# A change to a kernel

A Trainium2 kernel in Tile. Each change is traced through the code before it is run; then its result is given, and at the end why.

## The inputs

From the reference program:

~~~python
kernel_name = 'mk_adj_resnorm_d2_adj_64_6da680'
def setup_inputs(seed: int = 0):
    np.random.seed(seed)
    _w = jnp.asarray
    def _rec_inputs():
        import jax
        import jax.numpy as jnp
        _gk = jax.random.key(seed)
        x = -9.806e-05 + 1 * jax.random.normal(jax.random.fold_in(_gk, 1), (4096, 64), jnp.float32)
        _a = jax.random.bernoulli(jax.random.fold_in(_gk, 2), 0.00390625, (4096, 4096))
        _af = _a.astype(jnp.float32)
        adj = _af
        return x, adj
    x, adj = _rec_inputs()
    def _L0_gnn_setup():
        import jax, jax.numpy as jnp
        import numpy as np
        N, D_IN, D_OUT = (8192, 64, 64)
        MAX_NEIGH = 100
        DECAY = 0.5
        key = jax.random.key(seed)
        k1, k2, k3, k4 = jax.random.split(key, 4)
        stdv = 1.0 / np.sqrt(D_OUT)
        inputs = {'input': jax.random.normal(k1, (N, D_IN), dtype=jnp.float32), 'adj': jax.random.randint(k2, (N, N), 0, 2).astype(jnp.float32), 'weight': jax.random.uniform(k3, (D_IN, D_OUT), minval=-stdv, maxval=stdv, dtype=jnp.float32), 'bias': jax.random.uniform(k4, (D_OUT,), minval=-stdv, maxval=stdv, dtype=jnp.float32)}
        return inputs
    _L0_gnn_all = _L0_gnn_setup()
    _L0_gnn_in = {k: v for k, v in _L0_gnn_all.items() if k in ('weight', 'bias', )}
    del _L0_gnn_all
    def _L1_gnn_setup():
        import jax, jax.numpy as jnp
        import numpy as np
        N, D_IN, D_OUT = (16384, 64, 64)
        AVG_DEG = 32.0
        L2_EPS = 1e-12
        key = jax.random.key(seed)
        kx, ka, kw, kb = jax.random.split(key, 4)
        X = jax.random.normal(kx, (N, D_IN), dtype=jnp.float32)
        adj = (jax.random.uniform(ka, (N, N)) < AVG_DEG / N).astype(jnp.float32)
        bound = 1.0 / np.sqrt(2 * D_IN)
        W = jax.random.uniform(kw, (2 * D_IN, D_OUT), dtype=jnp.float32, minval=-bound, maxval=bound)
        b = jax.random.uniform(kb, (D_OUT,), dtype=jnp.float32, minval=-bound, maxval=bound)
        return {'X': X, 'adj': adj, 'W': W, 'b': b}
    _L1_gnn_all = _L1_gnn_setup()
    _L1_gnn_in = {k: v for k, v in _L1_gnn_all.items() if k in ('W', 'b', )}
    del _L1_gnn_all
    return {
        "x": x,
        "adj": adj,
        "L0_gnn_weight": _L0_gnn_in["weight"],
        "L0_gnn_bias": _L0_gnn_in["bias"],
        "L1_gnn_W": _L1_gnn_in["W"],
        "L1_gnn_b": _L1_gnn_in["b"],
    }
~~~

## The kernel

This version passes the check below.

~~~python
from collections import defaultdict
from contextlib import ExitStack
import concourse.bass as bass
import concourse.tile as tile
from concourse import mybir
from concourse.bass import ts
from concourse._compat import with_exitstack
F32 = mybir.dt.float32
BF16 = mybir.dt.bfloat16
FP16 = mybir.dt.float16
F8 = mybir.dt.float8e4
I16 = mybir.dt.int16
I32 = mybir.dt.int32
AF = mybir.ActivationFunctionType
ALU = mybir.AluOpType
AX = mybir.AxisListType
PE = mybir.EngineType.PE
ACT = mybir.EngineType.Activation
DVE = mybir.EngineType.DVE
POOL = mybir.EngineType.Pool
SP = mybir.EngineType.SP
P = 128
R = 512
TB = R // P
KB = 4
H = P // 2
MAX_NEIGH = 100
STEP = 128.0
W_EXP = 127 - MAX_NEIGH
LO = 2048.0
LN_EPS = 1e-5
L2_EPS = 1e-12
QUOTA = 4
KEPT = 4
@with_exitstack
def adj_resnorm_kernel(
    ctx: ExitStack,
    tc: tile.TileContext,
    x: bass.AP,
    x_pairs: bass.AP,
    adjT: bass.AP,
    w0: bass.AP,
    b0: bass.AP,
    w1: bass.AP,
    b1: bass.AP,
    out: bass.AP,
):
    nc = tc.nc
    D = w0.shape[0]
    NG, NK = adjT.shape[0], adjT.shape[1]
    NB = NK * KB
    NH = 2 * NB
    NS = NG * NK
    PSUM = bass.MemoryType.PSUM
    const = ctx.enter_context(tc.tile_pool(name="const", bufs=1))
    a16p = ctx.enter_context(tc.tile_pool(name="a16", bufs=23))
    a8p = ctx.enter_context(tc.tile_pool(name="a8", bufs=KEPT * (NK - KEPT)))
    wp = ctx.enter_context(tc.tile_pool(name="wp", bufs=2))
    epi = ctx.enter_context(tc.tile_pool(name="epi", bufs=2))
    one = ctx.enter_context(tc.tile_pool(name="one", bufs=3))
    small = ctx.enter_context(tc.tile_pool(name="small", bufs=2))
    ps_v = ctx.enter_context(tc.tile_pool(name="ps_v", bufs=2, space=PSUM))
    ps_a = ctx.enter_context(tc.tile_pool(name="ps_a", bufs=1, space=PSUM))
    ps_m = ctx.enter_context(tc.tile_pool(name="ps_m", bufs=2, space=PSUM))
    ctx.enter_context(tc.manual_schedule(engines={PE, ACT, DVE, POOL, SP}))
    chunks = []
    for g in range(NG):
        n = 1 if g == 0 else 2 if g < 4 else 4
        chunks += [[(g, k) for k in range(k0, k0 - n, -1)] for k0 in range(NK - 1, -1, -n)]
    steps = [s for c in chunks for s in c]
    when = {s: i for i, s in enumerate(steps)}
    A = [[None] * NK for _ in range(NG)]
    loads = iter(steps)
    def load_next(n=1, pieces=1):
        for _ in range(n):
            s = next(loads, None)
            if s is None:
                return
            g, k = s
            a = a16p.tile([P, KB, R], BF16, tag="a16", name=f"a16_{g}_{k}")
            for h in range(pieces):
                qs = slice(h * KB // pieces, (h + 1) * KB // pieces)
                nc.gpsimd.dma_start(out=a[:, qs, :], in_=adjT[g, k][:, qs, :])
            A[g][k] = a
    x1 = const.tile([P, NB, D], F32, name="x1")
    xhl = const.tile([P, NB, 2 * D], FP16, name="xhl")
    x1hl = const.tile([P, NB, 2 * D], FP16, name="x1hl")
    c1 = const.tile([P, NB, D], F32, name="c1")
    xp = c1
    def load_xp(k):
        nc.gpsimd.dma_start(out=xp[:, ts(k, KB), :], in_=x_pairs[:, ts(k, KB), :])
    def load_x(g):
        nc.gpsimd.dma_start(out=x1[:, ts(g, TB), :], in_=x[:, ts(g, TB), :])
    load_next(1, pieces=2)
    dist = epi.tile([P, P], I32, tag="hT", name="dist")
    nc.gpsimd.iota(dist, [[1, P]], base=0, channel_multiplier=-1)
    of_p = epi.tile([P, P], I32, tag="y", name="of_p")
    nc.gpsimd.iota(of_p, [[2, KB], [2 * KB, 16], [1, 2]], base=0, channel_multiplier=-1)
    of_m = epi.tile([P, P], I32, tag="z", name="of_m")
    nc.gpsimd.iota(of_m, [[4, 2], [1, 2], [2 * KB, 16], [2, 2]], base=0, channel_multiplier=-1)
    for k in range(NK - 1, 0, -2):
        load_xp(k)
        load_xp(k - 1)
        load_next()
    idle = epi.tile([P, R], BF16, tag="near", name="idle")
    nc.vector.memset(idle, 0.0)
    PW = 2 * NK - 2
    pick = const.tile([P, PW + 32], BF16, name="pick")
    nc.vector.memset(pick, 0.0)
    nc.vector.memset(pick[0:H, PW : PW + 1], 1.0)
    nc.vector.memset(pick[H:P, PW + 1 : PW + 2], 1.0)
    ones = const.tile([P, 1], BF16, name="ones")
    nc.vector.memset(ones, 1.0)
    zero = const.tile([P, 1], F32, name="zero")
    nc.vector.memset(zero, 0.0)
    eps_ln = const.tile([P, 1], F32, name="eps_ln")
    nc.vector.memset(eps_ln, LN_EPS)
    tri = const.tile([P, H], BF16, name="tri")
    ident = const.tile([P, P], F32, name="ident")
    nc.vector.tensor_scalar(ident, dist, 0.0, None, ALU.is_equal)
    for c in range(2):
        rows = slice(c * H, (c + 1) * H)
        nc.vector.tensor_scalar(tri[rows], dist[rows, rows], 0.0, -STEP, ALU.is_lt, ALU.mult)
        nc.vector.scalar_tensor_tensor(
            tri[rows], ident[rows, rows], STEP * MAX_NEIGH, tri[rows], ALU.mult, ALU.add
        )
    mine = const.tile([P, 2 * NK, H], BF16, name="mine")
    for q in range(KB):
        rows = slice(q * 32, (q + 1) * 32)
        one_hot = ident[rows, q * 32 : q * 32 + 2 * NK].unsqueeze(2).to_broadcast([32, 2 * NK, H])
        if q % 2:
            nc.scalar.mul(mine[rows], one_hot, STEP)
        else:
            nc.vector.tensor_scalar(mine[rows], one_hot, STEP, None, ALU.mult)
    has = epi.tile([P, P], BF16, tag="sq", name="has")
    nc.vector.tensor_scalar(has, of_p, 0.0, None, ALU.is_equal)
    past = epi.tile([P, P], BF16, tag="hT", name="past")
    nc.vector.tensor_scalar(past, of_m, 0.0, None, ALU.is_lt)
    pf = ps_m.tile([P, P], F32, tag="m", name="pf")
    nc.tensor.matmul(pf, lhsT=has[0:NH, :], rhs=past[0:NH, :], start=True, stop=True)
    further = const.tile([P, P], BF16, name="further")
    nc.vector.tensor_copy(further, pf)
    most = const.tile([P, 1], F32, name="most")
    nc.vector.memset(most, MAX_NEIGH)
    less = const.tile([P, 1], F32, name="less")
    nc.vector.memset(less, -STEP * MAX_NEIGH)
    w0_sb = const.tile([P, D], F32, name="w0_sb")
    wn_sb = const.tile([P, D], F32, name="wn_sb")
    w1_sb = const.tile([D + 1, 2 * D], F32, name="w1_sb")
    b0_sb = const.tile([P, D], F32, name="b0_sb")
    part = {}
    deg = const.tile([P, NB], F32, name="deg")
    least = const.tile([P, NB], F32, name="least")
    x1T = const.tile([D + 1, R], F32, name="x1T")
    nc.vector.memset(x1T[D : D + 1, :], 1.0)
    def load_weights():
        nc.sync.dma_start(out=w0_sb[0:D, :], in_=w0)
        nc.sync.dma_start(out=w0_sb[D:P, :], in_=w0)
        nc.sync.dma_start(out=b0_sb, in_=b0.partition_broadcast(P))
        nc.sync.dma_start(out=w1_sb[0:D, 0:D], in_=w1[0:D, :])
        nc.sync.dma_start(out=w1_sb[0:D, D : 2 * D], in_=w1[D : 2 * D, :])
        nc.sync.dma_start(out=w1_sb[D : D + 1, 0:D], in_=b1[None, :])
        nc.sync.dma_start(out=wn_sb[0:D, :], in_=w1[D : 2 * D, :])
        nc.sync.dma_start(out=wn_sb[D:P, :], in_=w1[D : 2 * D, :])
    xrs = {}
    def split_x(k):
        bs = ts(k, KB)
        nc.scalar.copy(xhl[:, bs, 0:D], xp[:, bs, :])
        xrs[k] = epi.tile([P, KB, D], F32, tag="z", name=f"xr_{k}")
        nc.gpsimd.tensor_tensor(xrs[k], xp[:, bs, :], xhl[:, bs, 0:D], ALU.subtract)
    def split_x_low(k):
        nc.vector.tensor_scalar(xhl[:, ts(k, KB), D : 2 * D], xrs[k], LO, None, ALU.mult)
    def prepare():
        nc.vector.tensor_scalar(w0_sb[0:D, :], w0_sb[0:D, :], 2.0**W_EXP, None, ALU.mult)
        nc.vector.tensor_scalar(w0_sb[D:P, :], w0_sb[D:P, :], 2.0**W_EXP / LO, None, ALU.mult)
        nc.vector.memset(w1_sb[D : D + 1, D : 2 * D], 0.0)
    def prepare_last():
        nc.vector.tensor_scalar(wn_sb[D:P, :], wn_sb[D:P, :], 1.0 / LO, None, ALU.mult)
    def add_b0(g):
        xs = x1[:, ts(g, TB), :]
        nc.gpsimd.tensor_tensor(xs, xs, b0_sb.unsqueeze(1).to_broadcast([P, TB, D]), ALU.add)
    cnt = {}
    cs = {}
    near = {}
    def count(g, k, first, last):
        if first:
            cnt[g] = ps_m.tile([P, R], F32, tag="m", name=f"cnt_{g}_{k}")
        for q in range(KB):
            nc.tensor.matmul(
                cnt[g][q * 32 : (q + 1) * 32, :],
                lhsT=pick[:, PW - 2 * k : PW - 2 * k + 32],
                rhs=A[g][k][:, q, :],
                start=first,
                stop=last,
            )
        if last:
            new = one.tile([P, R], BF16, tag="cs", name=f"cs_{g}_{k}")
            if g in cs:
                nc.vector.tensor_tensor(new, cnt[g], cs[g], ALU.add)
            else:
                nc.vector.tensor_copy(new, cnt[g])
            cs[g] = new
    def spread(g, k):
        pr = ps_m.tile([P, R], F32, tag="m", name=f"rep_{g}_{k}")
        nc.tensor.matmul(pr, lhsT=further, rhs=cs[g], start=True, stop=True)
        near[g] = epi.tile([P, R], BF16, tag="near", name=f"near_{g}_{k}")
        nc.scalar.activation(near[g], pr, AF.Relu, bias=most, scale=-1.0)
    halves = [slice(0, H), slice(H, P)]
    def weigh(g, k, nr):
        w = wp.tile([P, KB, R], I16, tag="w", name=f"w_{g}_{k}")
        v = [ps_v.tile([P, 2, R], F32, tag="v", name=f"v_{g}_{k}_{i}") for i in range(2)]
        for i in range(2):
            for r in range(2):
                for c in range(2):
                    nc.tensor.matmul(
                        v[i][halves[c], r, :],
                        lhsT=tri[halves[r], :],
                        rhs=A[g][k][halves[r], 2 * i + c, :],
                        start=True,
                        stop=False,
                    )
        for i in range(2):
            for r in range(2):
                rows = slice((2 * i + r) * 32, (2 * i + r + 1) * 32)
                nc.tensor.matmul(
                    v[i][:, r, :],
                    lhsT=mine[rows, 2 * k : 2 * k + 2, :],
                    rhs=nr[rows, :],
                    start=False,
                    stop=True,
                )
        nc.scalar.activation(w[:, 0:2, :], v[0], AF.Relu, bias=less)
        nc.vector.tensor_scalar(w[:, 2:4, :], v[1], -STEP * MAX_NEIGH, 0.0, ALU.add, ALU.max)
        return w
    acc0 = {}
    def gather(g, k, w):
        if k == NK - 1:
            acc0[g] = ps_a.tile([P, R], F32, tag="acc0", name=f"acc0_{g}")
        for q in range(KB):
            b = k * KB + q
            nc.tensor.matmul(
                acc0[g],
                lhsT=xhl[:, b, :],
                rhs=w[:, q, :].bitcast(BF16),
                start=(k, q) == (NK - 1, 0),
                stop=(k, q) == (0, KB - 1),
            )
    def second(acc, g, b, first, last):
        nc.tensor.matmul(acc, lhsT=x1hl[:, b, :], rhs=A[g][b // KB][:, b % KB, :], start=first, stop=last)
    to_keep = [(g, k, h) for g in range(KEPT) for k in range(NK - 1, KEPT - 1, -1) for h in range(2)]
    kept = {}
    def keep_next():
        if not to_keep:
            return
        g, k, h = to_keep.pop(0)
        if h == 0:
            kept[g, k] = a8p.tile([P, KB, R], F8, tag="a8", name=f"a8_{g}_{k}")
        qs = slice(h * KB // 2, (h + 1) * KB // 2)
        nc.scalar.copy(kept[g, k][:, qs, :], A[g][k][:, qs, :], saturate=False)
        if h == 1:
            A[g][k] = kept[g, k]
    jobs = [(0, 0, 2), (1, 0, 2), (2, 0, 2), (3, 0, 3), (2, 2, 4), (0, 2, 4), (1, 2, 4)]
    jobs += [(g, 0, g) for g in range(4, NG - 1)]
    have = {g: 0 for g in range(NG)}
    acc1 = {}
    todo = [(g, b, b == k0 * KB, b == k1 * KB - 1) for g, k0, k1 in jobs for b in range(k0 * KB, k1 * KB)]
    def ready(i, g, b):
        k = b // KB
        return i >= NK * (k + 1) + 7 and i >= when[g, k]
    def evict_part(g):
        acc = acc1.pop(g)
        if g in part:
            nc.vector.tensor_tensor(part[g], acc, part[g], ALU.add)
        else:
            part[g] = const.tile([P, R], F32, name=f"part_{g}")
            nc.vector.tensor_copy(part[g], acc)
    def some_sums(i, n):
        done = None
        while n and todo and done is None and ready(i, todo[0][0], todo[0][1]):
            g, b, first, last = todo.pop(0)
            if first:
                acc1[g] = ps_a.tile([P, R], F32, tag="acc1", name=f"acc_part_{g}_{b}")
            second(acc1[g], g, b, first, last)
            have[g] = b // KB + 1
            n -= 1
            if last:
                done = g
        return done
    ep = {}
    def root_a(v, eps, name):
        s = small.tile([P, v.shape[1]], F32, tag="s", name=f"s_{name}")
        nc.scalar.activation(s, v, AF.Sqrt, bias=eps)
        return s
    def root_b(s, v, eps, name):
        q = small.tile([P, v.shape[1]], F32, tag="q", name=f"q_{name}")
        nc.vector.tensor_tensor(q, s, s, ALU.mult)
        nc.vector.scalar_tensor_tensor(q, q, eps, v, ALU.add, ALU.add)
        r = small.tile([P, v.shape[1]], F32, tag="r", name=f"r_{name}")
        nc.vector.reciprocal(q, q)
        nc.vector.scalar_tensor_tensor(r, s, 2.0, q, ALU.mult, ALU.mult)
        return r
    def moments(y, name):
        n = y.shape[1]
        st = small.tile([P, n, 6], F32, tag="st", name=f"st_{name}")
        mv = small.tile([P, n, 2], F32, tag="mv", name=f"mv_{name}")
        for t in range(n):
            nc.vector.bn_stats(st[:, t, :], y[:, t, :])
        for t in range(n):
            nc.vector.bn_aggr(mv[:, t, :], st[:, t, :])
        return mv
    def first_hT(g):
        ep["hT", g] = epi.tile([P, R], F32, tag="hT", name=f"hT0_{g}")
        nc.scalar.copy(ep["hT", g], acc0[g])
    def first_pz(g):
        pz = ep["pz", g] = ps_m.tile([P, TB, D + 1], F32, tag="m", name=f"pz0_{g}")
        for t in range(TB):
            nc.tensor.matmul(pz[:, t, 0:D], lhsT=ep["hT", g][:, ts(t, P)], rhs=w0_sb, start=True, stop=True)
        for t in range(TB):
            nc.tensor.matmul(pz[:, t, D : D + 1], lhsT=cs[g][:, ts(t, P)], rhs=ones, start=True, stop=True)
    def first_y(g):
        pz = ep["pz", g]
        y = ep["y", g] = epi.tile([P, TB, D], F32, tag="y", name=f"y0_{g}")
        nc.vector.tensor_tensor(y, pz[:, :, 0:D], x1[:, ts(g, TB), :], ALU.add)
        nc.vector.tensor_scalar(deg[:, ts(g, TB)], pz[:, :, D], 1.0, 1.0, ALU.add, ALU.max)
    def first_mv(g):
        ep["mv", g] = moments(ep["y", g], f"l0_{g}")
    def first_least(g):
        m = least[:, ts(g, TB)]
        nc.vector.tensor_scalar(m, deg[:, ts(g, TB)], L2_EPS, None, ALU.mult)
        nc.vector.tensor_tensor(m, m, m, ALU.mult)
    def first_s(g):
        ep["s", g] = root_a(ep["mv", g][:, :, 1], eps_ln, f"l0_{g}")
    def first_r(g):
        ep["r", g] = root_b(ep["s", g], ep["mv", g][:, :, 1], eps_ln, f"l0_{g}")
    def first_x1(g):
        mv, y, r = ep["mv", g], ep["y", g], ep["r", g]
        for t in range(TB):
            nc.vector.tensor_scalar(
                x1[:, g * TB + t, :], y[:, t, :], mv[:, t, 0:1], r[:, t : t + 1], ALU.subtract, ALU.mult
            )
    def first_hi(g):
        nc.scalar.copy(x1hl[:, ts(g, TB), 0:D], x1[:, ts(g, TB), :])
    def first_xl(g):
        xl = ep["xl", g] = epi.tile([P, TB, D], F32, tag="z", name=f"xl_{g}")
        nc.vector.tensor_tensor(xl, x1[:, ts(g, TB), :], x1hl[:, ts(g, TB), 0:D], ALU.subtract)
    def first_lo(g):
        nc.scalar.mul(x1hl[:, ts(g, TB), D : 2 * D], ep["xl", g], LO)
    def first_px(g):
        px = ep["px", g] = ps_m.tile([D, R], F32, tag="m", name=f"px_{g}")
        for t in range(TB):
            nc.tensor.transpose(px[:, ts(t, P)], x1[:, g * TB + t, :], ident)
    def first_x1T(g):
        nc.scalar.copy(x1T[0:D, :], ep["px", g])
    def first_pu(g):
        pu = ep["pu", g] = ps_m.tile([P, TB, 2 * D], F32, tag="m", name=f"pu_{g}")
        for t in range(TB):
            nc.tensor.matmul(pu[:, t, :], lhsT=x1T[:, ts(t, P)], rhs=w1_sb, start=True, stop=True)
    def first_c1(g):
        pu = ep["pu", g]
        t1 = epi.tile([P, TB, D], F32, tag="sq", name=f"t1_{g}")
        nc.vector.tensor_tensor(t1, pu[:, :, 0:D], deg[:, ts(g, TB)].unsqueeze(2).to_broadcast([P, TB, D]), ALU.mult)
        nc.vector.tensor_tensor(c1[:, ts(g, TB), :], pu[:, :, D : 2 * D], t1, ALU.add)
    hooks = defaultdict(list)
    def at(i, engine, fn, *args):
        hooks[i, engine].append((fn, args))
    def run(i, engine):
        for fn, args in hooks.pop((i, engine), []):
            fn(*args)
    for k in range(NK):
        i = when[0, k]
        at(i, POOL, split_x, k)
        at(i, DVE, split_x_low, k)
    at(NK - 2, DVE, prepare)
    at(2 * NK + 2, DVE, prepare_last)
    for g in range(NG):
        at(g, POOL, load_x, g)
        at(NK + g, POOL, add_b0, g)
    for g in range(NG - 1):
        i = NK * (g + 1)
        at(i + 1, ACT, first_hT, g)
        at(i + 1, PE, first_pz, g)
        at(i + 2, DVE, first_y, g)
        at(i + 3, DVE, first_mv, g)
        at(i + 4, ACT, first_s, g)
        at(i + 4, DVE, first_r, g)
        at(i + 5, DVE, first_x1, g)
        at(i + 5, DVE, first_least, g)
        at(i + 6, ACT, first_hi, g)
        at(i + 6, DVE, first_xl, g)
        at(i + 6, PE, first_px, g)
        at(i + 7, ACT, first_lo, g)
        at(i + 7, ACT, first_x1T, g)
        at(i + 7, PE, first_pu, g)
        at(i + 8, DVE, first_c1, g)
    pi = ps_m.tile([P, R], F32, tag="m", name="pi")
    for i in range(12):
        nc.tensor.matmul(pi, lhsT=idle[:, 0:P], rhs=idle, start=True, stop=True)
    count(0, NK - 1, True, True)
    nc.vector.memset(w0_sb, 0.0)
    load_weights()
    spread(0, NK - 1)
    held = None
    for c, chunk in enumerate(chunks):
        ahead = chunks[c + 1] if c + 1 < len(chunks) else []
        n, m = len(chunk), len(ahead)
        shares = [ahead[i * m // n : (i + 1) * m // n] for i in range(n)]
        for i in range(0, n - 1, 2):
            shares[i : i + 2] = [shares[i] + shares[i + 1], []]
        nr = near[chunk[0][0]]
        for (g, k), share in zip(chunk, shares):
            i = when[g, k]
            run(i, ACT)
            run(i, POOL)
            load_next()
            for s in share:
                count(*s, s == ahead[0], s == ahead[-1])
            w = weigh(g, k, nr)
            done = some_sums(i, QUOTA)
            if share and share[-1] == ahead[-1]:
                spread(*ahead[-1])
            if i >= NK:
                keep_next()
            if held is not None:
                gather(*held)
            held = (g, k, w)
            run(i, PE)
            run(i, DVE)
            if done is not None:
                evict_part(done)
    assert not todo
    L = NG - 1
    acc = {}
    def own(g, k0, k1):
        for b in range(k0 * KB, k1 * KB):
            second(acc[g], g, b, b == have[g] * KB, b == NB - 1)
    def last_hT(g):
        ep["hT", g] = epi.tile([P, R], F32, tag="hT", name=f"hT1_{g}")
        if g in part:
            nc.vector.tensor_tensor(ep["hT", g], acc[g], part[g], ALU.add)
        else:
            nc.scalar.copy(ep["hT", g], acc[g])
    def blocks(u):
        return slice(u[0] * TB, (u[-1] + 1) * TB)
    def last_pz(u):
        pz = ep["pz1", u] = ps_m.tile([P, len(u) * TB, D], F32, tag="m", name=f"pz1_{u[0]}")
        for t in range(len(u) * TB):
            h = ep["hT", u[t // TB]]
            nc.tensor.matmul(pz[:, t, :], lhsT=h[:, ts(t % TB, P)], rhs=wn_sb, start=True, stop=True)
    def last_z(u):
        n = len(u) * TB
        z = ep["z", u] = epi.tile([P, n, D], F32, tag="z", name=f"z_{u[0]}")
        nc.vector.tensor_tensor(z, ep["pz1", u], c1[:, blocks(u), :], ALU.add)
        nc.scalar.activation(z, z, AF.Relu)
        sq = ep["sq", u] = epi.tile([P, n, D], F32, tag="sq", name=f"sq_{u[0]}")
        nc.scalar.activation(sq, z, AF.Square)
    def last_ss(u):
        ss = ep["ss", u] = small.tile([P, len(u) * TB], F32, tag="ss", name=f"ss_{u[0]}")
        nc.vector.tensor_reduce(ss, ep["sq", u], AX.X, ALU.add)
        nc.vector.tensor_tensor(ss, ss, least[:, blocks(u)], ALU.max)
        ep["sn", u] = root_a(ss, zero, f"n_{u[0]}")
    def last_y(u, engine):
        n = len(u) * TB
        rn = root_b(ep["sn", u], ep["ss", u], zero, f"n_{u[0]}")
        y = ep["y1", u] = epi.tile([P, n, D], F32, tag="y", name=f"y1_{u[0]}")
        nc.vector.tensor_tensor(y, ep["z", u], rn.unsqueeze(2).to_broadcast([P, n, D]), ALU.mult)
        for h, g in enumerate(u):
            ys = y[:, ts(h, TB), :]
            engine.tensor_tensor(ys, ys, x1[:, ts(g, TB), :], ALU.add)
    def last_mv(u):
        ep["mv1", u] = moments(ep["y1", u], f"l1_{u[0]}")
        ep["s1", u] = root_a(ep["mv1", u][:, :, 1], eps_ln, f"l1_{u[0]}")
    def last_off(u):
        n = len(u) * TB
        mv = ep["mv1", u]
        r = ep["r1", u] = root_b(ep["s1", u], mv[:, :, 1], eps_ln, f"l1_{u[0]}")
        off = ep["off", u] = small.tile([P, n], F32, tag="off", name=f"off_{u[0]}")
        nc.vector.scalar_tensor_tensor(off, mv[:, :, 0], -1.0, r, ALU.mult, ALU.mult)
        ep["o", u] = wp.tile([P, n, D], F32, tag="w", name=f"o_{u[0]}")
    def last_o(u, t0, t1, on_dve=False):
        y, mv, r, off, o = (ep[n, u] for n in ("y1", "mv1", "r1", "off", "o"))
        for t in range(t0, t1):
            if on_dve:
                nc.vector.tensor_scalar(
                    o[:, t, :], y[:, t, :], mv[:, t, 0:1], r[:, t : t + 1], ALU.subtract, ALU.mult
                )
            else:
                nc.scalar.activation(
                    o[:, t, :], y[:, t, :], AF.Identity, bias=off[:, t : t + 1], scale=r[:, t : t + 1]
                )
    def store(u):
        for h, g in enumerate(u):
            nc.sync.dma_start(out=out[g], in_=ep["o", u][:, ts(h, TB), :])
    gather(*held)
    run(NS, DVE)
    first_hT(L)
    va = ps_v.tile([P, 2, R], F32, tag="v", name="va")
    vb = ps_v.tile([P, 2, R], F32, tag="v", name="vb")
    acc.update({0: va[:, 0, :], 1: vb[:, 0, :], 4: va[:, 1, :], 5: vb[:, 1, :]})
    for g, tag in ((2, "acc0"), (3, "acc1")):
        acc[g] = ps_a.tile([P, R], F32, tag=tag, name=f"acc_right_{g}")
    own(0, have[0], have[0] + 1)
    first_pz(L)
    first_y(L)
    first_mv(L)
    first_s(L)
    first_r(L)
    first_x1(L)
    first_hi(L)
    first_xl(L)
    first_lo(L)
    first_least(L)
    own(0, have[0] + 1, L)
    own(1, have[1], L)
    first_px(L)
    first_x1T(L)
    own(0, L, NG)
    last_hT(0)
    own(1, L, NG)
    last_hT(1)
    first_pu(L)
    first_c1(L)
    units = [(0, 1), (2, 3), (4, 5), (6,), (7,)]
    for i, u in enumerate(units):
        prev = units[i - 1] if 0 < i < len(units) - 1 else None
        new = units[i + 1] if i + 1 < len(units) else ()
        for g in new:
            if g > 5:
                acc[g] = ps_a.tile([P, R], F32, tag=f"acc{g % 2}", name=f"acc_right_{g}")
        mid = min(have[new[0]] + 2, NG) if new and i else None
        if mid:
            own(new[0], have[new[0]], mid)
        last_pz(u)
        for g in new:
            own(g, mid if mid and g == new[0] else have[g], NG)
        last_z(u)
        if prev:
            last_off(prev)
            last_o(prev, 0, 2)
        last_ss(u)
        last_y(u, nc.gpsimd if len(u) > 1 else nc.vector)
        if prev:
            last_o(prev, 2, len(prev) * TB)
            store(prev)
        if new == units[-1]:
            last_mv(u)
            last_off(u)
            last_o(u, 0, TB)
            store(u)
            last_hT(L)
            continue
        if new:
            last_hT(new[0])
        last_mv(u)
        for g in new[1:]:
            last_hT(g)
    u = units[-1]
    last_off(u)
    last_o(u, 0, TB // 2)
    last_o(u, TB // 2, TB, on_dve=True)
    store(u)
_INS = ["x", "x_pairs", "adjT", "L0_gnn_weight", "L0_gnn_bias", "L1_gnn_W", "L1_gnn_b"]
def kernel(**inputs):
    import numpy as np
    import concourse.bacc as bacc
    from concourse.bass_utils import run_bass_kernel_spmd
    n, d = inputs["x"].shape
    arrays = dict(inputs)
    a = np.asarray(arrays.pop("adj")).reshape(n // R, R, n // (KB * P), KB, P)
    arrays["adjT"] = a.transpose(0, 2, 4, 3, 1)
    v = np.asarray(inputs["x"])
    arrays["x"] = v.reshape(n // P, P, d).transpose(1, 0, 2)
    v = v.reshape(n // (2 * P), 2, 2, P // 2, d)
    arrays["x_pairs"] = v.transpose(1, 3, 0, 2, 4).reshape(P, n // P, d)
    nc = bacc.Bacc("TRN2", target_bir_lowering=False, num_devices=1)
    sent, args = {}, []
    for name in _INS:
        v = np.ascontiguousarray(arrays[name])
        sent[f"in_{name}_dram"] = v
        args.append(nc.dram_tensor(f"in_{name}_dram", v.shape, mybir.dt.from_np(v.dtype), kind="ExternalInput").ap())
    args.append(nc.dram_tensor("out_0_dram", (n // R, P, TB, d), F32, kind="ExternalOutput").ap())
    with tile.TileContext(nc) as tc:
        adj_resnorm_kernel(tc, *args)
    r = run_bass_kernel_spmd(nc, [sent], core_ids=[0])
    o = r.results[0]["out_0_dram"]
    return np.ascontiguousarray(o.transpose(0, 2, 1, 3)).reshape(n, d)
~~~

## The check

Each version is built for the chip and then run in the instruction-level simulator with its race detector on. The run must end, and the outputs must be finite and agree with the reference within bounds. A version can fail by a data race, a semaphore race, a deadlock, NaN or inf, wrong values, a read of memory that it has not written, or a refusal by the build. The simulator fills memory that was never written with NaN and refuses most reads of bytes that still belong to an earlier tile. Tile gives a tile its slot at its first write; tiles of one tag take their slots in the order in which the code first writes them, while other ready work may be reordered; a deadlock over slots is found when the kernel is built.

## Change 1, to the kernel above

~~~diff
--- before.py
+++ after.py
@@ -94,14 +94,15 @@
     load_next(1, pieces=2)
     dist = epi.tile([P, P], I32, tag="hT", name="dist")
     nc.gpsimd.iota(dist, [[1, P]], base=0, channel_multiplier=-1)
+    load_next()
     of_p = epi.tile([P, P], I32, tag="y", name="of_p")
     nc.gpsimd.iota(of_p, [[2, KB], [2 * KB, 16], [1, 2]], base=0, channel_multiplier=-1)
     of_m = epi.tile([P, P], I32, tag="z", name="of_m")
     nc.gpsimd.iota(of_m, [[4, 2], [1, 2], [2 * KB, 16], [2, 2]], base=0, channel_multiplier=-1)
-    for k in range(NK - 1, 0, -2):
+    load_xp(NK - 1)
+    for k in range(NK - 2, 2, -1):
+        load_next()
         load_xp(k)
-        load_xp(k - 1)
-        load_next()
     idle = epi.tile([P, R], BF16, tag="near", name="idle")
     nc.vector.memset(idle, 0.0)
     PW = 2 * NK - 2
@@ -115,15 +116,12 @@
     nc.vector.memset(zero, 0.0)
     eps_ln = const.tile([P, 1], F32, name="eps_ln")
     nc.vector.memset(eps_ln, LN_EPS)
-    tri = const.tile([P, H], BF16, name="tri")
     ident = const.tile([P, P], F32, name="ident")
     nc.vector.tensor_scalar(ident, dist, 0.0, None, ALU.is_equal)
-    for c in range(2):
-        rows = slice(c * H, (c + 1) * H)
-        nc.vector.tensor_scalar(tri[rows], dist[rows, rows], 0.0, -STEP, ALU.is_lt, ALU.mult)
-        nc.vector.scalar_tensor_tensor(
-            tri[rows], ident[rows, rows], STEP * MAX_NEIGH, tri[rows], ALU.mult, ALU.add
-        )
+    has = epi.tile([P, P], BF16, tag="sq", name="has")
+    nc.vector.tensor_scalar(has, of_p, 0.0, None, ALU.is_equal)
+    past = epi.tile([P, P], BF16, tag="hT", name="past")
+    nc.vector.tensor_scalar(past, of_m, 0.0, None, ALU.is_lt)
     mine = const.tile([P, 2 * NK, H], BF16, name="mine")
     for q in range(KB):
         rows = slice(q * 32, (q + 1) * 32)
@@ -132,14 +130,13 @@
             nc.scalar.mul(mine[rows], one_hot, STEP)
         else:
             nc.vector.tensor_scalar(mine[rows], one_hot, STEP, None, ALU.mult)
-    has = epi.tile([P, P], BF16, tag="sq", name="has")
-    nc.vector.tensor_scalar(has, of_p, 0.0, None, ALU.is_equal)
-    past = epi.tile([P, P], BF16, tag="hT", name="past")
-    nc.vector.tensor_scalar(past, of_m, 0.0, None, ALU.is_lt)
-    pf = ps_m.tile([P, P], F32, tag="m", name="pf")
-    nc.tensor.matmul(pf, lhsT=has[0:NH, :], rhs=past[0:NH, :], start=True, stop=True)
-    further = const.tile([P, P], BF16, name="further")
-    nc.vector.tensor_copy(further, pf)
+    tri = const.tile([P, H], BF16, name="tri")
+    for c in range(2):
+        rows = slice(c * H, (c + 1) * H)
+        nc.vector.tensor_scalar(tri[rows], dist[rows, rows], 0.0, -STEP, ALU.is_lt, ALU.mult)
+        nc.vector.scalar_tensor_tensor(
+            tri[rows], ident[rows, rows], STEP * MAX_NEIGH, tri[rows], ALU.mult, ALU.add
+        )
     most = const.tile([P, 1], F32, name="most")
     nc.vector.memset(most, MAX_NEIGH)
     less = const.tile([P, 1], F32, name="less")
@@ -260,7 +257,7 @@
         if h == 1:
             A[g][k] = kept[g, k]
     jobs = [(0, 0, 2), (1, 0, 2), (2, 0, 2), (3, 0, 3), (2, 2, 4), (0, 2, 4), (1, 2, 4)]
-    jobs += [(g, 0, g) for g in range(4, NG - 1)]
+    jobs += [(g, 0, g) for g in range(4, NG - 2)]
     have = {g: 0 for g in range(NG)}
     acc1 = {}
     todo = [(g, b, b == k0 * KB, b == k1 * KB - 1) for g, k0, k1 in jobs for b in range(k0 * KB, k1 * KB)]
@@ -373,8 +370,8 @@
     at(NK - 2, DVE, prepare)
     at(2 * NK + 2, DVE, prepare_last)
     for g in range(NG):
-        at(g, POOL, load_x, g)
-        at(NK + g, POOL, add_b0, g)
+        at(NK * g + 3, POOL, load_x, g)
+        at(NK * g + 7, POOL, add_b0, g)
     for g in range(NG - 1):
         i = NK * (g + 1)
         at(i + 1, ACT, first_hT, g)
@@ -395,6 +392,10 @@
     pi = ps_m.tile([P, R], F32, tag="m", name="pi")
     for i in range(12):
         nc.tensor.matmul(pi, lhsT=idle[:, 0:P], rhs=idle, start=True, stop=True)
+    pf = ps_m.tile([P, P], F32, tag="m", name="pf")
+    nc.tensor.matmul(pf, lhsT=has[0:NH, :], rhs=past[0:NH, :], start=True, stop=True)
+    further = const.tile([P, P], BF16, name="further")
+    nc.vector.tensor_copy(further, pf)
     count(0, NK - 1, True, True)
     nc.vector.memset(w0_sb, 0.0)
     load_weights()
@@ -412,9 +413,12 @@
             run(i, ACT)
             run(i, POOL)
             load_next()
+            if i < 3:
+                load_xp(2 - i)
+            w = weigh(g, k, nr) if i == 0 else None
             for s in share:
                 count(*s, s == ahead[0], s == ahead[-1])
-            w = weigh(g, k, nr)
+            w = w or weigh(g, k, nr)
             done = some_sums(i, QUOTA)
             if share and share[-1] == ahead[-1]:
                 spread(*ahead[-1])
@@ -430,75 +434,115 @@
     assert not todo
     L = NG - 1
     acc = {}
-    def own(g, k0, k1):
-        for b in range(k0 * KB, k1 * KB):
+    a_half, b_half = slice(0, R // 2), slice(R // 2, R)
+    def own(g, b0, b1):
+        for b in range(b0, b1):
             second(acc[g], g, b, b == have[g] * KB, b == NB - 1)
+    def own_half(rows, b0, b1):
+        for b in range(b0, b1):
+            nc.tensor.matmul(
+                acc[L, rows.start],
+                lhsT=x1hl[:, b, :],
+                rhs=A[L][b // KB][:, b % KB, rows],
+                start=b == 0,
+                stop=b == NB - 1,
+            )
     def last_hT(g):
         ep["hT", g] = epi.tile([P, R], F32, tag="hT", name=f"hT1_{g}")
         if g in part:
             nc.vector.tensor_tensor(ep["hT", g], acc[g], part[g], ALU.add)
         else:
             nc.scalar.copy(ep["hT", g], acc[g])
-    def blocks(u):
-        return slice(u[0] * TB, (u[-1] + 1) * TB)
+    def half_hT(rows):
+        if rows.start == 0:
+            ep["hT", L] = epi.tile([P, R], F32, tag="hT", name=f"hT1_{L}")
+        nc.scalar.copy(ep["hT", L][:, rows], acc[L, rows.start])
+    def unit(*slabs):
+        return "_".join(map(str, slabs)), [g * TB + t for g in slabs for t in range(TB)]
+    def half_unit(h):
+        return f"{L}{'ab'[h]}", [L * TB + 2 * h, L * TB + 2 * h + 1]
+    def spans(bs):
+        for t in range(0, len(bs), TB):
+            n = min(TB, len(bs) - t)
+            yield slice(t, t + n), slice(bs[t], bs[t] + n)
     def last_pz(u):
-        pz = ep["pz1", u] = ps_m.tile([P, len(u) * TB, D], F32, tag="m", name=f"pz1_{u[0]}")
-        for t in range(len(u) * TB):
-            h = ep["hT", u[t // TB]]
-            nc.tensor.matmul(pz[:, t, :], lhsT=h[:, ts(t % TB, P)], rhs=wn_sb, start=True, stop=True)
+        name, bs = u
+        pz = ep["pz1", name] = ps_m.tile([P, len(bs), D], F32, tag="m", name=f"pz1_{name}")
+        for t, b in enumerate(bs):
+            h = ep["hT", b // TB]
+            nc.tensor.matmul(pz[:, t, :], lhsT=h[:, ts(b % TB, P)], rhs=wn_sb, start=True, stop=True)
     def last_z(u):
-        n = len(u) * TB
-        z = ep["z", u] = epi.tile([P, n, D], F32, tag="z", name=f"z_{u[0]}")
-        nc.vector.tensor_tensor(z, ep["pz1", u], c1[:, blocks(u), :], ALU.add)
-        nc.scalar.activation(z, z, AF.Relu)
-        sq = ep["sq", u] = epi.tile([P, n, D], F32, tag="sq", name=f"sq_{u[0]}")
-        nc.scalar.activation(sq, z, AF.Square)
+        name, bs = u
+        z = ep["z", name] = epi.tile([P, len(bs), D], F32, tag="z", name=f"z_{name}")
+        for t, c in spans(bs):
+            nc.vector.tensor_tensor(z[:, t, :], ep["pz1", name][:, t, :], c1[:, c, :], ALU.add)
+    def last_sq(u, on_act):
+        name, bs = u
+        z = ep["z", name]
+        sq = ep["sq", name] = epi.tile([P, len(bs), D], F32, tag="sq", name=f"sq_{name}")
+        if on_act:
+            nc.scalar.activation(sq, z, AF.Relu)
+            nc.scalar.activation(sq, sq, AF.Square)
+        else:
+            nc.vector.scalar_tensor_tensor(sq, z, 0.0, z, ALU.max, ALU.mult)
     def last_ss(u):
-        ss = ep["ss", u] = small.tile([P, len(u) * TB], F32, tag="ss", name=f"ss_{u[0]}")
-        nc.vector.tensor_reduce(ss, ep["sq", u], AX.X, ALU.add)
-        nc.vector.tensor_tensor(ss, ss, least[:, blocks(u)], ALU.max)
-        ep["sn", u] = root_a(ss, zero, f"n_{u[0]}")
-    def last_y(u, engine):
-        n = len(u) * TB
-        rn = root_b(ep["sn", u], ep["ss", u], zero, f"n_{u[0]}")
-        y = ep["y1", u] = epi.tile([P, n, D], F32, tag="y", name=f"y1_{u[0]}")
-        nc.vector.tensor_tensor(y, ep["z", u], rn.unsqueeze(2).to_broadcast([P, n, D]), ALU.mult)
-        for h, g in enumerate(u):
-            ys = y[:, ts(h, TB), :]
-            engine.tensor_tensor(ys, ys, x1[:, ts(g, TB), :], ALU.add)
+        name, bs = u
+        ss = ep["ss", name] = small.tile([P, len(bs)], F32, tag="ss", name=f"ss_{name}")
+        nc.vector.tensor_reduce(ss, ep["sq", name], AX.X, ALU.add)
+        for t, c in spans(bs):
+            nc.vector.tensor_tensor(ss[:, t], ss[:, t], least[:, c], ALU.max)
+        ep["sn", name] = root_a(ss, zero, f"n_{name}")
+    def last_rn(u):
+        name, bs = u
+        ep["rn", name] = root_b(ep["sn", name], ep["ss", name], zero, f"n_{name}")
+    def last_y(u, on_pool):
+        name, bs = u
+        n = len(bs)
+        y = ep["y1", name] = epi.tile([P, n, D], F32, tag="y", name=f"y1_{name}")
+        rn = ep["rn", name].unsqueeze(2).to_broadcast([P, n, D])
+        nc.vector.scalar_tensor_tensor(y, ep["z", name], 0.0, rn, ALU.max, ALU.mult)
+        engine = nc.gpsimd if on_pool else nc.vector
+        for t, c in spans(bs):
+            engine.tensor_tensor(y[:, t, :], y[:, t, :], x1[:, c, :], ALU.add)
     def last_mv(u):
-        ep["mv1", u] = moments(ep["y1", u], f"l1_{u[0]}")
-        ep["s1", u] = root_a(ep["mv1", u][:, :, 1], eps_ln, f"l1_{u[0]}")
-    def last_off(u):
-        n = len(u) * TB
-        mv = ep["mv1", u]
-        r = ep["r1", u] = root_b(ep["s1", u], mv[:, :, 1], eps_ln, f"l1_{u[0]}")
-        off = ep["off", u] = small.tile([P, n], F32, tag="off", name=f"off_{u[0]}")
-        nc.vector.scalar_tensor_tensor(off, mv[:, :, 0], -1.0, r, ALU.mult, ALU.mult)
-        ep["o", u] = wp.tile([P, n, D], F32, tag="w", name=f"o_{u[0]}")
-    def last_o(u, t0, t1, on_dve=False):
-        y, mv, r, off, o = (ep[n, u] for n in ("y1", "mv1", "r1", "off", "o"))
-        for t in range(t0, t1):
-            if on_dve:
+        name, bs = u
+        mv = ep["mv1", name] = moments(ep["y1", name], f"l1_{name}")
+        ep["s1", name] = root_a(mv[:, :, 1], eps_ln, f"l1_{name}")
+    def last_r(u, on_act):
+        name, bs = u
+        mv = ep["mv1", name]
+        r = ep["r1", name] = root_b(ep["s1", name], mv[:, :, 1], eps_ln, f"l1_{name}")
+        if on_act:
+            off = ep["off", name] = small.tile([P, len(bs)], F32, tag="off", name=f"off_{name}")
+            nc.vector.scalar_tensor_tensor(off, mv[:, :, 0], -1.0, r, ALU.mult, ALU.mult)
+    def last_o(u, on_act):
+        name, bs = u
+        y, mv, r = ep["y1", name], ep["mv1", name], ep["r1", name]
+        o = wp.tile([P, len(bs), D], F32, tag="w", name=f"o_{name}")
+        for t in range(len(bs)):
+            if on_act:
+                off = ep["off", name]
+                nc.scalar.activation(
+                    o[:, t, :], y[:, t, :], AF.Identity, bias=off[:, t : t + 1], scale=r[:, t : t + 1]
+                )
+            else:
                 nc.vector.tensor_scalar(
                     o[:, t, :], y[:, t, :], mv[:, t, 0:1], r[:, t : t + 1], ALU.subtract, ALU.mult
                 )
-            else:
-                nc.scalar.activation(
-                    o[:, t, :], y[:, t, :], AF.Identity, bias=off[:, t : t + 1], scale=r[:, t : t + 1]
-                )
-    def store(u):
-        for h, g in enumerate(u):
-            nc.sync.dma_start(out=out[g], in_=ep["o", u][:, ts(h, TB), :])
+        for t, c in spans(bs):
+            g, c0 = divmod(c.start, TB)
+            nc.sync.dma_start(out=out[g][:, c0 : c0 + c.stop - c.start, :], in_=o[:, t, :])
     gather(*held)
     run(NS, DVE)
     first_hT(L)
     va = ps_v.tile([P, 2, R], F32, tag="v", name="va")
     vb = ps_v.tile([P, 2, R], F32, tag="v", name="vb")
-    acc.update({0: va[:, 0, :], 1: vb[:, 0, :], 4: va[:, 1, :], 5: vb[:, 1, :]})
-    for g, tag in ((2, "acc0"), (3, "acc1")):
-        acc[g] = ps_a.tile([P, R], F32, tag=tag, name=f"acc_right_{g}")
-    own(0, have[0], have[0] + 1)
+    def acc_of(g, tag, rows=R, name=None):
+        return ps_a.tile([P, rows], F32, tag=tag, name=f"acc_right_{name or g}")
+    acc.update({5: va[:, 0, :], 2: vb[:, 0, :], 1: va[:, 1, :], 4: vb[:, 1, :]})
+    acc[0] = acc_of(0, "acc1")
+    last = L * KB
+    own(5, 20, 24)
     first_pz(L)
     first_y(L)
     first_mv(L)
@@ -509,55 +553,98 @@
     first_xl(L)
     first_lo(L)
     first_least(L)
-    own(0, have[0] + 1, L)
-    own(1, have[1], L)
+    own(5, 24, last)
+    own(2, 16, last)
     first_px(L)
     first_x1T(L)
-    own(0, L, NG)
-    last_hT(0)
-    own(1, L, NG)
-    last_hT(1)
+    own(0, 16, 24)
+    own(5, last, NB)
+    last_hT(5)
+    own(2, last, NB)
+    last_hT(2)
     first_pu(L)
     first_c1(L)
-    units = [(0, 1), (2, 3), (4, 5), (6,), (7,)]
-    for i, u in enumerate(units):
-        prev = units[i - 1] if 0 < i < len(units) - 1 else None
-        new = units[i + 1] if i + 1 < len(units) else ()
-        for g in new:
-            if g > 5:
-                acc[g] = ps_a.tile([P, R], F32, tag=f"acc{g % 2}", name=f"acc_right_{g}")
-        mid = min(have[new[0]] + 2, NG) if new and i else None
-        if mid:
-            own(new[0], have[new[0]], mid)
-        last_pz(u)
-        for g in new:
-            own(g, mid if mid and g == new[0] else have[g], NG)
-        last_z(u)
-        if prev:
-            last_off(prev)
-            last_o(prev, 0, 2)
-        last_ss(u)
-        last_y(u, nc.gpsimd if len(u) > 1 else nc.vector)
-        if prev:
-            last_o(prev, 2, len(prev) * TB)
-            store(prev)
-        if new == units[-1]:
-            last_mv(u)
-            last_off(u)
-            last_o(u, 0, TB)
-            store(u)
-            last_hT(L)
-            continue
-        if new:
-            last_hT(new[0])
-        last_mv(u)
-        for g in new[1:]:
-            last_hT(g)
-    u = units[-1]
-    last_off(u)
-    last_o(u, 0, TB // 2)
-    last_o(u, TB // 2, TB, on_dve=True)
-    store(u)
+    u = unit(5, 2)
+    last_pz(u)
+    own(0, 24, NB)
+    last_z(u)
+    last_sq(u, True)
+    last_hT(0)
+    last_ss(u)
+    own(1, 16, NB)
+    last_rn(u)
+    last_hT(1)
+    last_y(u, True)
+    own(4, 16, 24)
+    v = unit(0, 1)
+    last_pz(v)
+    own(4, 24, NB)
+    last_z(v)
+    last_sq(v, True)
+    last_mv(u)
+    last_ss(v)
+    last_hT(4)
+    last_r(u, True)
+    last_o(u, True)
+    acc[3] = acc_of(3, "acc0")
+    own(3, 12, NB)
+    last_rn(v)
+    last_y(v, True)
+    last_hT(3)
+    acc[6] = acc_of(6, "acc1")
+    own(6, 0, 8)
+    u = unit(4, 3)
+    last_pz(u)
+    last_mv(v)
+    last_z(u)
+    last_sq(u, True)
+    last_r(v, True)
+    last_ss(u)
+    last_o(v, True)
+    own(6, 8, NB)
+    last_rn(u)
+    last_y(u, True)
+    last_hT(6)
+    acc[L, 0] = acc_of(L, "acc0", R // 2, "7a")
+    own_half(a_half, 0, NB // 2)
+    last_mv(u)
+    v = unit(6)
+    last_pz(v)
+    own_half(a_half, NB // 2, NB)
+    last_r(u, True)
+    last_z(v)
+    last_sq(v, False)
+    last_ss(v)
+    half_hT(a_half)
+    last_o(u, True)
+    last_rn(v)
+    last_y(v, True)
+    acc[L, R // 2] = acc_of(L, "acc1", R // 2, "7b")
+    own_half(b_half, 0, NB // 2)
+    u, w = half_unit(0), half_unit(1)
+    last_pz(u)
+    own_half(b_half, NB // 2, NB)
+    last_z(u)
+    last_sq(u, False)
+    last_ss(u)
+    last_mv(v)
+    last_rn(u)
+    last_y(u, False)
+    half_hT(b_half)
+    last_pz(w)
+    last_r(v, True)
+    last_o(v, True)
+    last_z(w)
+    last_sq(w, False)
+    last_ss(w)
+    last_mv(u)
+    last_rn(w)
+    last_y(w, False)
+    last_r(u, True)
+    last_o(u, True)
+    last_mv(w)
+    last_r(w, False)
+    last_o(w, False)
 _INS = ["x", "x_pairs", "adjT", "L0_gnn_weight", "L0_gnn_bias", "L1_gnn_W", "L1_gnn_b"]
 def kernel(**inputs):
     import numpy as np
~~~

### Trace

**1. The diff, hunk by hunk.**
- Setup loads: six `load_next` calls replace five; `load_xp` 7..3 goes here, on the Pool queue (tag `a16`, buffer `c1`).
- Constants: `has`/`past` (tags `sq`, `hT`) move up, `tri` moves down, `pf`/`further` leave.
- `jobs`: `range(4, NG - 1)` becomes `range(4, NG - 2)`.
- Hooks: `load_x` at 8g+3, `add_b0` at 8g+7.
- `pf` (ps_m tag `m`) is now written after `pi`.
- Main loop: `load_xp(2 - i)` for i<3; `weigh` precedes `count` at i=0.
- - Tail: rewritten into block units; slab 7 is halved; tags `acc0`, `acc1`, `v`, `m`, `hT`, `z`, `sq`, `y`, `w` and the small ones are touched.

Sizes: x has 4096 rows, so NG=8, NK=8, KB=4, NB=32, NS=64, TB=4, D=64.

**2. Are the x pairs loaded before use?** `at(i, POOL, split_x, k)` uses i=when[0,k]=7-k. Pairs 7..3 are requested before the loop. Pair 2 is requested at i=0 and read at i=5; pair 1 at i=1, read at i=6; pair 0 at i=2, read at i=7. `xp = c1`, and the first `first_c1` runs at i=16, after all of the splits in code order, so the tracked dependencies order the reuse. This closes on `load_xp(2 - i)`.

**3. Residual rows.** For g=0, `load_x` is at 3, `add_b0` at 7, and `first_y` at 10. For g=4: 35, 39, 42. For g=7: 59, 63, then `first_y(L)` after the loop. All of these hook indices are below 64, so none is skipped. The writer precedes the reader in each case.

**4. Setup tiles.** `has` and `past` are written before `nc.tensor.matmul(pf, lhsT=has[0:NH, :], ...)`. Tag `hT` holds `dist` and `past` in its two slots; the third, `hT0_0`, comes at i=9, after `tri` has read `dist` and `pf` has read `past`. Tag `m` runs pi, pf, cnt; the `cnt` tile waits for `pi`'s last matmul, which precedes it on the PE. `further` is written before `spread(0, NK - 1)`. No fault here.

**5. What does the shorter `jobs` list leave for the tail?** The list is now (0,0,2), (1,0,2), (2,0,2), (3,0,3), (2,2,4), (0,2,4), (1,2,4), (4,0,4), (5,0,5). The job (6,0,6) is gone. Final `have`: 4, 4, 4, 3, 4, 5, 0, 0. The tail starts match: `own(5, 20, 24)`, `own(2, 16, last)`, `own(0, 16, 24)`, `own(1, 16, NB)`, `own(4, 16, 24)`, `own(3, 12, NB)`, `own(6, 0, 8)`. In `own`, the start flag `b == have[g] * KB` is met at each first block. Values are covered exactly once.

But slab 6 now needs all of its eight adjacency tiles after the loop. Do they still fit?

**6. Count of a16 tiles that must live to the tail.** The pool line is unchanged: `a16p = ... bufs=23`. A slot is freed only after every accessor of its tile.
- Slabs 0..3, k=7..4: `keep_next` copies them to `a8` and `A[g][k] = kept[g, k]` redirects the later reads. There are 32 halves, one per step, i=8..39. These 16 tiles are released in the loop.
- Slabs 0, 1 and 2, k=0..3: consumed by `some_sums`. Released.
- Slab 3: k=0..2 consumed; k=3 is not kept, since `to_keep` stops at KEPT=4, and is read by `own(3, 12, NB)`. 1 remains.
- Slab 4: k=4..7 remain, 4 tiles.
- Slab 5: k=5..7 remain, 3 tiles.
- Slab 6: k=0..7 remain, 8 tiles.
- Slab 7: k=0..7 remain, 8 tiles, read by `own_half`.

The sum is 1+4+3+8+8 = 24, against 23 slots. In the passing code slab 6 leaves only k=6,7, so the sum is 18.

**7. Is the 24th really needed before any is released?** Six loads precede the loop, and step i issues load number i+6 (counting from 0). Load 63, tile (7,0), is issued at i=57. Of the 63 earlier tiles, at most 31 (slabs 0..3 without (3,3)), 4 (slab 4) and 5 (slab 5) can be freed, which is 40. That leaves 23 live tiles in 23 slots, each with its last reader in the tail.

Tile (7,0) therefore waits for a tail matmul such as `own(5, 20, 24)` or `own_half`. Inside the loop, the chunk (7,7)..(7,4) covers steps 56..59; shares are paired, so step 58 carries `count` of (7,1) and (7,0). That matmul reads `rhs=A[g][k][:, q, :]` and waits for the load of (7,0). `manual_schedule(engines={PE, ...})` keeps PE in written order, so no tail matmul can overtake `count(7,0)`. `weigh(7,0)` at i=63 has the same need.

The cycle: load (7,0) → slot release → tail `second` on PE → `count(7,0)` on PE → load (7,0).

**8. Can anything break the cycle?** The readers of the 23 tiles are PE matmuls after `gather(*held)`. No a8 copy covers them, since `to_keep` has g<4 and k≥4 only. The drain of `todo` makes `assert not todo` hold, but frees no more. `bufs=KEPT * (NK - KEPT)` = 16 concerns a8 only. Nothing closes this suspicion.

**9. Remaining places, briefly.** PSUM: ps_v 2 slots × 2 banks, ps_a 2 banks, ps_m 2 banks, eight in all, unchanged. A half accumulator of 256 fp32 fits in one bank. va holds accumulators 5 and 1 in separate banks, vb holds 2 and 4; each accumulation has its own 2 KiB bank, so the PSUM page's warning that `first_mm` clears the whole bank does no harm. The GpSimd adds in `last_y` use `y` and `x1`, both SBUF, which respects the Trainium skill's PSUM page rule that GpSimd cannot touch PSUM. `scalar_tensor_tensor(sq, z, 0.0, z, ALU.max, ALU.mult)` takes two SBUF inputs from the same quadrant. Each half store writes two blocks through `divmod(c.start, TB)`: for 7a block 28 gives g=7, c0=0; for 7b block 30 gives c0=2. No refusal shows.

**10. Weighing.** The only certain fault is the slot count: 24 long-lived `a16` tiles in 23 slots under a fixed PE order. It holds on every schedule and should be found when the kernel is built, ahead of any numerical check. The forecast is a slot deadlock.

Verdict before the run: it deadlocks (chance of passing: 3 in 100).

### Result

The version deadlocked.

~~~text
DeadlockException: Deadlock detected!
Tile a16_7_0_2492 (needed by I-2493, InstDMACopy from kernel.py::83) is waiting for a slot of tag 'a16' of pool 'a16' (bufs=23); all of that tag's slots are held by a16_3_3_1059, a16_4_4_1371, a16_4_5_1325, a16_4_6_1283, a16_4_7_1234, a16_5_5_1661, a16_5_6_1625, a16_5_7_1577, a16_6_0_2185, a16_6_1_2143, a16_6_2_2109, a16_6_3_2058, a16_6_4_2024, a16_6_5_1981, a16_6_6_1941, a16_6_7_1895, a16_7_1_2455, a16_7_2_2427, a16_7_3_2380, a16_7_4_2350, a16_7_5_2306, a16_7_6_2267, a16_7_7_2222.
If the tiles on a line above must be live at the same time, raise bufs= for their tag or give some of them another tag.
[cut]
~~~

## Trying a fix

Steps 6 and 7 found it: `a16_7_0` is the 24th long-lived tile, and the 23 listed holders match their count, `a16_4_4` included. One must retire in the loop; a 24th buffer costs 4096 bytes where printed SBUF sizes appear to leave less, so slab 4 sums k=4 early.

~~~diff
--- before.py
+++ after.py
@@ -258,5 +258,5 @@
             A[g][k] = kept[g, k]
     jobs = [(0, 0, 2), (1, 0, 2), (2, 0, 2), (3, 0, 3), (2, 2, 4), (0, 2, 4), (1, 2, 4)]
-    jobs += [(g, 0, g) for g in range(4, NG - 2)]
+    jobs += [(g, 0, 5) for g in range(4, NG - 2)]
     have = {g: 0 for g in range(NG)}
     acc1 = {}
@@ -576,5 +576,5 @@
     last_hT(1)
     last_y(u, True)
-    own(4, 16, 24)
+    own(4, 20, 24)
     v = unit(0, 1)
     last_pz(v)
~~~

Slab 4 sums (4,4) at step 48, when `x1hl` for k=4 is already written. Slab 5's jobs then end at step 53, so 41 slots are freed before load (7,0) at step 57. `have[4]` becomes 5, and the tail starts at block 20 with its start flag. No memory is added. The remaining risk is a fault of the rewritten tail that the deadlock hid; its tag rotations look sound, so a pass is likely. Chance of passing: 88 in 100.

The patched version passed the check.

The run confirms the count: with (4,4) consumed in the loop, 23 long-lived tiles fit 23 slots and the values agree. The patched version was not run on a chip. It cures the fault, giving up only four matmuls of slab 4's tail share. "One must retire in the loop" is too strong: the message also offers raising `bufs`, which was not tried, so the space estimate is untested. The two edits were tested only together.

## Why change 1 failed

The deciding rule is that a tile keeps its slot until every accessor has finished, so tiles whose last reader stands in the tail cannot lend a slot to a load that the loop itself reads. It comes from how Tile releases tiles, and the fixed PE order under `manual_schedule` turns the wait into a cycle. Before the change, job (6, 0, 6) consumed six of slab 6's tiles in the loop and left 18 for the tail.

On a chip. The build stops while the instructions are being ordered, so no program exists and nothing reaches a chip.

The trace in hindsight. The forecast was right. Step 6 decided it, with step 7 placing the waiting load and closing the cycle; both hold, and so do the `have` values of step 5. Step 8's doubt whether anything breaks the cycle is settled by the result; its "The readers of the 23 tiles" holds only of the last readers, since `count` and `weigh` read those tiles in the loop too. The closures in steps 2, 3, 4 and 9 were not tested in the simulator by the failing run, since the build stopped first; the patched version passed with the code they cover unchanged except for slab 4's job and its tail start. No second fault showed.

To carry over. When a change moves the last read of pooled tiles from the loop to a tail that the same in-order engine runs later, count the tiles of that tag that live to the tail against `bufs`, including the last load the loop itself needs.
